# A change to a kernel

A Trainium2 kernel in raw Bass. Each change is traced through the code before it is run; then its result is given, and at the end why.

## The inputs

The reference program's inputs, by name, type and shape:

~~~text
x: float32 [8, 100, 512]
ctx_1024: float32 [8, 722, 512]
mask_Bx1x1xS2_ik0: int32 [8, 1, 1, 722]
g_xattn: float32 [2]
g_ffn: float32 [2]
L0_xattn_Wq: float32 [512, 512]
L0_xattn_Wk: float32 [512, 512]
L0_xattn_Wv: float32 [512, 512]
L0_xattn_Wp: float32 [512, 512]
L0_xattn_bp: float32 [512]
L0_xattn_ln_g: float32 [32]
L0_xattn_ln_b: float32 [32]
L0_ffn_gate_weight: float32 [32, 512]
L0_ffn_e_score_correction_bias: float32 [32]
L0_ffn_experts_gate_up: float32 [32, 512, 512]
L0_ffn_experts_down: float32 [32, 512, 256]
L0_ffn_shared_gate_w: float32 [512, 512]
L0_ffn_shared_up_w: float32 [512, 512]
L0_ffn_shared_down_w: float32 [512, 512]
L1_xattn_Wq: float32 [512, 512]
L1_xattn_bq: float32 [512]
L1_xattn_Wk: float32 [512, 512]
L1_xattn_bk: float32 [512]
L1_xattn_Wv: float32 [512, 512]
L1_xattn_bv: float32 [512]
L1_xattn_Wo: float32 [512, 512]
L1_xattn_bo: float32 [512]
L1_ffn_w_router: float32 [8, 512]
L1_ffn_w_gate: float32 [1024, 512]
L1_ffn_w_down: float32 [8, 512, 1024]
~~~

## The kernel

This version passes the check below. Parts that the changes do not touch are left out, as marked.

~~~python
from contextlib import ExitStack
import concourse.bass as bass
from concourse import mybir
F32 = mybir.dt.float32
F32R = mybir.dt.float32r
I32 = mybir.dt.int32
ALU = mybir.AluOpType
ACT = mybir.ActivationFunctionType
AX = mybir.AxisListType.X
P = 128
B, SQ, SK, D = 8, 100, 722, 512
NT = B * SQ
NK = D // P
H = 16
HD = D // H
GH = P // HD
NG = H // GH
# ... lines 18 to 20 left out
KOFF = 512 - KHALF[0]
LN_EPS = 1e-5
L0_SCALE = 8.0 / HD
L1_SCALE = float(1.0 / (HD ** 0.5))
NEG = 1e9
E0, I0, TOP0, GRP0, TOPG0 = 32, 256, 6, 8, 4
MB0 = (NT * TOP0 + E0 * (P - 1)) // P
W0_SCALE = 2.5
E1, HID1, TOP1 = 8, 1024, 2
NI1 = HID1 // P
CAP1 = -(-NT * 5 // (E1 * 4))
C_LNG, C_LNB, C_BK, C_BQ, C_BV, C_GX, C_GF = 0, 1, 2, 6, 10, 14, 16
NCOLS = 18
PRIMED = 1
def prime(eng, *sems):
    for s in sems:
        eng.sem_inc(s, PRIMED)
class Chain:
    def __init__(self, eng, sem):
        self.eng, self.sem, self.n = eng, sem, 0
    def step(self, ins):
        self.n += 1
        ins.then_inc(self.sem, 1)
        self.eng.wait_ge(self.sem, self.n)
# ... lines 45 to 48 left out
def project_context(nc, sem, A, S):
    with ExitStack() as ctx:
        sb = lambda name, shape, dt=F32: ctx.enter_context(nc.sbuf_tensor(name, shape, dt))
# ... lines 52 to 60 left out
        mask_raw = sb("mask_raw", [P, SK], I32)
# ... lines 62 to 67 left out
        kst = [[sb(f"kst{L}_{part}", [P, SK], F32R) for part in "hl"] for L in range(2)]
# ... lines 69 to 73 left out
        row = slice(KOFF, KOFF + SK)
# ... lines 75 to 95 left out
        def _(sp):
            prime(sp, *k_stored, *v_stored)
            for i, n in enumerate(w_names):
# ... lines 99 to 103 left out
            with sp.Fori(0, B // 2) as it:
                for par in range(2):
                    n = it * 2 + par
                    sp.wait_ge(k1f_done, n * NK + PRIMED)
                    sp.dma_start(mask_raw[:], A["mask"][bass.ds(n, 1), :].broadcast_to([P, SK])).then_inc(mask_in, 16)
# ... lines 109 to 126 left out
        def _(pe):
            prime(pe, v_done)
            def product(out, wt, k, cols, first, last):
                wh, wl, xh, xl = wt
                nc.tensor.matmul(out, wh, xh, start=first, stop=False)
# ... lines 132 to 174 left out
        def _(act):
            prime(act, ln_done, *hi_done)
            for i, n in enumerate(w_names):
# ... lines 178 to 185 left out
            with act.Fori(0, B // 2) as it:
                for par in range(2):
# ... lines 188 to 190 left out
                    for m in range(NK):
                        r = n * NK + m
                        act.wait_ge(k0_done, r + 1)
                        nc.scalar.activation(sq[:], psK[0][:, row], ACT.Square).then_inc(sq_done, 1)
# ... lines 195 to 197 left out
                        nc.scalar.activation(lnv[:], psR[:, row], ACT.Ln, bias=S["eps"][:, 0:1]).then_inc(ln_done, 1)
# ... lines 199 to 205 left out
        def _(pool):
            prime(pool, *lo_done)
# ... lines 208 to 223 left out
        def _(dve):
            prime(dve, k0n_done, k1f_done, *v_copied)
            link = Chain(dve, dch).step
            dve.wait_ge(w_in[0], 16)
            heads = w_raw[:, 0].rearrange("p c (h d) -> p (c h) d", d=HD)
            link(nc.vector.tensor_reduce(w_mean[:], heads, axis=AX, op=ALU.add))
            link(nc.vector.tensor_scalar(w_mean[:], w_mean[:], 1.0 / HD, None, ALU.mult))
            nc.vector.tensor_tensor(heads, heads, w_mean[:].unsqueeze(2).broadcast_to([P, NK * H, HD]), ALU.subtract).then_inc(w_hid, 1)
            for i, n in enumerate(w_names):
                dve.wait_ge(w_hid, i + 2)
                nc.vector.tensor_tensor(w_lo[n][:], w_raw[:, i % 2], w_hi[n][:], ALU.subtract).then_inc(w_ready, 1)
            with dve.Fori(0, B // 2) as it:
                for par in range(2):
# ... lines 237 to 240 left out
                    for m in range(NK):
# ... lines 242 to 251 left out
                        nc.vector.tensor_tensor(k0n[:], psK[0][:, row], lnv[:], ALU.mult).then_inc(k0n_done, 1)
# ... lines 253 to 255 left out
                        nc.vector.tensor_scalar(k0f[:], k0n[:], S["cols"][:, C_LNG:C_LNG + 1], S["cols"][:, C_LNB:C_LNB + 1],
                                                ALU.mult, ALU.add).then_inc(k0f_done, 1)
                        dve.wait_ge(k1_done, r + 1)
                        dve.wait_ge(lo_done[1], r + PRIMED)
                        nc.vector.scalar_tensor_tensor(k1f[:], psK[1][:, row], S["cols"][:, C_BK + m:C_BK + m + 1], keep[:],
                                                       ALU.add, ALU.mult).then_inc(k1f_done, 1)
                        v_out(3 * m + 2)
def norm_and_transpose(nc, sem, tag, S, T, ps_t):
# ... lines 264 to 268 left out
    def vector(dve, link):
# ... lines 270 to 276 left out
        nc.vector.tensor_scalar(var, mv[:, :, 1], LN_EPS, None, ALU.add).then_inc(mv_done, 1)
# ... lines 278 to 280 left out
        link(nc.vector.tensor_tensor(t, y, y, ALU.mult))
        link(nc.vector.tensor_tensor(t, t, var, ALU.mult))
        link(nc.vector.tensor_scalar(t, t, -0.5, 1.5, ALU.mult, ALU.add))
        link(nc.vector.tensor_tensor(t, t, y, ALU.mult))
        for b in range(B):
            nc.vector.tensor_scalar(xn[:, b, :], x[:, b, :], mv[:, b, 0:1], t[:, b:b + 1], ALU.subtract, ALU.mult).then_inc(xn_done, 1)
# ... lines 287 to 306 left out
def norm_tiles(sb):
    return {"xn": sb("xn", [SQ, B, D]), "xT": sb("xT", [P, NK, NT]), "st": sb("bn_st", [SQ, B, 6]),
            "mv": sb("bn_mv", [SQ, B, 2]), "rs": sb("bn_rs", [SQ, 4 * B])}
def queries(nc, sem, L, A, S):
    HALF = NT // 2
    tag = f"q{L}"
    with ExitStack() as ctx:
        sb = lambda name, shape, dt=F32: ctx.enter_context(nc.sbuf_tensor(f"{tag}_{name}", shape, dt))
        ps = lambda name, shape: ctx.enter_context(nc.psum_tensor(f"{tag}_{name}", shape, F32))
# ... lines 316 to 335 left out
        def _(sp):
            sp.dma_start(wq[:], A[f"wT_q{L}"].rearrange("(c p) n -> p c n", p=P)).then_inc(w_in, 16)
            for i, (m, h) in enumerate(steps):
                sp.wait_ge(lo_done, i + 1)
                sp.wait_ge(hi_done, i + 1)
                for part, t in enumerate((q_hi, q_lo)):
# ... lines 342 to 345 left out
        def _(pe):
# ... lines 347 to 354 left out
            for i, (m, h) in enumerate(steps):
# ... lines 356 to 364 left out
        def _(act):
# ... lines 366 to 383 left out
        def _(dve):
            link = Chain(dve, dch).step
            dve.wait_ge(w_in, 16)
            if L == 0:
                heads = wq[:].rearrange("p c (h d) -> p (c h) d", d=HD)
                link(nc.vector.tensor_reduce(w_mean[:], heads, axis=AX, op=ALU.add))
                link(nc.vector.tensor_scalar(w_mean[:], w_mean[:], 1.0 / HD, None, ALU.mult))
                link(nc.vector.tensor_scalar(gb[:], S["cols"][:, C_LNG:C_LNB + 1], L0_SCALE, None, ALU.mult))
                nc.vector.tensor_tensor(heads, heads, w_mean[:].unsqueeze(2).broadcast_to([P, NK * H, HD]), ALU.subtract).then_inc(w_done, 1)
# ... lines 393 to 395 left out
            for i, (m, h) in enumerate(steps):
# ... lines 397 to 399 left out
                if L == 0:
                    dve.wait_ge(rstd_done, i + 1)
                    link(nc.vector.tensor_tensor(qn[:, i % 2], ps_q[i % 2][:, 0:HALF], lnv[:, i % 2], ALU.mult))
                    nc.vector.tensor_scalar(qf[:, i % 2], qn[:, i % 2], gb[:, 0:1], gb[:, 1:2], ALU.mult, ALU.add).then_inc(qf_done, 1)
                else:
                    dve.wait_ge(q_done, i + 1)
                    nc.vector.tensor_scalar(qf[:, i % 2], ps_q[i % 2][:, 0:HALF], S["cols"][:, C_BQ + m:C_BQ + m + 1], -L1_SCALE,
                                            ALU.add, ALU.mult).then_inc(qf_done, 1)
# ... lines 408 to 411 left out
def attention(nc, sem, L, A, S):
    tag = f"a{L}"
    with ExitStack() as ctx:
        sb = lambda name, shape, dt=F32: ctx.enter_context(nc.sbuf_tensor(f"{tag}_{name}", shape, dt))
        ps = lambda name, shape: ctx.enter_context(nc.psum_tensor(f"{tag}_{name}", shape, F32))
        k_st = [sb(f"k_st{i}", [3 * HD, GH, SK], F32R) for i in range(NG)]
        q_st = [sb(f"q_st{i}", [3 * HD, GH, SQ], F32R) for i in range(NG)]
# ... lines 419 to 422 left out
        mask_raw = sb("mask_raw", [SQ, SK], I32) if L else None
# ... lines 424 to 426 left out
        rsum = sb("rsum", [SQ, 2, GH])
        rinv = sb("rinv", [SQ, GH])
# ... lines 429 to 433 left out
        row = slice(KOFF, KOFF + SK)
# ... lines 435 to 447 left out
        def bodies(eng, body):
            body(0, first=True)
# ... lines 450 to 453 left out
        def _(sp):
            with sp.Fori(0, B) as b:
                if L:
                    sp.wait_ge(mask_done, b + PRIMED)
                    sp.dma_start(mask_raw[:], A["mask"][bass.ds(b, 1), :].broadcast_to([SQ, SK])).then_inc(mask_in, 16)
                for g in range(NG):
                    sp.wait_ge(rt_done[g], b + PRIMED)
                    for quad, (qp, kp) in enumerate(((0, 0), (0, 1), (1, 0))):
                        rows = slice(quad * HD, (quad + 1) * HD)
                        sp.dma_start(q_st[g][rows].bitcast(F32), S["Q"][qp, g * P:(g + 1) * P, bass.ds(b * SQ, SQ)]
# ... lines 464 to 470 left out
        def _(pe):
            prime(pe, *rt_done)
            def body(b, first=False, last=False):
                def scores(i):
                    n, g = b * H + i, i % H // GH
                    if i % GH == 0:
                        pe.wait_ge(loaded[g], (b + i // H + 1) * 16 * LOADS)
                    if not (first and i < 2):
                        pe.wait_ge(max_done if L else exp_done, n - 1)
                    for col, w, at in key_halves():
                        ins = nc.tensor.matmul(psS[i % 2][0:SQ, at:at + w], q_st[g][:, i % GH, :],
                                               k_st[g][:, i % GH, col:col + w], start=True, stop=True)
# ... lines 483 to 492 left out
                def values(i):
                    n, g, j = b * H + i, i % H // GH, i % GH
                    pe.wait_ge(tv_out, n + 1 + PRIMED)
                    pe.wait_ge(ts_out, n + 1 + PRIMED)
                    if j == 0 and not (first and g < 2):
                        pe.wait_ge(normed, b * NG + (i // GH - 1))
# ... lines 499 to 506 left out
                if first:
                    scores(0)
                    scores(1)
                for i in range(H):
# ... lines 511 to 513 left out
                    if not (first and i == 0):
                        values(i - 1)
                    if i % GH == 1 and not (first and i == 1):
                        sums_transpose(i // GH - 1)
# ... lines 518 to 523 left out
        def _(act):
            prime(act, ts_out)
            def body(b, first=False, last=False):
                def second_part(i):
                    n = b * H + i
                    act.wait_ge(t_done, n + 1)
                    if not (first and i < 2):
                        act.wait_ge(pv_done, n - 1)
                    nc.scalar.copy(probT[i % 2][:, CV * SQ:], psT[1][:, 0:(KC - CV) * SQ]).then_inc(ts_out, 1)
                for i in range(H):
                    n, g = b * H + i, i // GH
                    act.wait_ge(max_done, n + 1)
                    if not (first and i < 2):
                        act.wait_ge(t_done, n - 1)
                    if i % GH == 0 and not (first and g < 2):
                        act.wait_ge(rinv_done, b * NG + (g - 1))
                    src = scored[i % 4][:] if L else psS[i % 2][0:SQ, row]
                    nc.scalar.activation(prob[i % 2][:, 0:SK], src, ACT.Exp, bias=nmax[:, i % 4:i % 4 + 1], scale=-1.0 if L else 1.0,
                                         accum_out=rsum[:, g % 2, i % GH:i % GH + 1]).then_inc(exp_done, 1)
                    if not (first and i == 0):
# ... lines 544 to 548 left out
        def _(dve):
            prime(dve, mask_done, tv_out)
            for t in prob:
                nc.vector.memset(t[:, SK:], 0.0).then_inc(zeroed, 1)
            def body(b, first=False, last=False):
                def mask(after):
# ... lines 555 to 557 left out
                    nc.vector.tensor_scalar(masked[:], mask_raw[:], 0.0, NEG, ALU.is_equal, ALU.mult).then_inc(mask_done, 1)
                    dve.wait_ge(mask_done, b + (after + 1 + PRIMED))
                def row_max(i):
                    n = b * H + i
                    dve.wait_ge(s_done, n + 1)
                    if not (first and i < 4):
                        dve.wait_ge(exp_done, n - 3)
                    out = nmax[:, i % 4:i % 4 + 1]
                    if L:
                        nc.vector.memset(wait_here[:, i % 2:i % 2 + 1], 0.0)
                        nc.vector.tensor_tensor_reduce(out=scored[i % 4][:], in0=psS[i % 2][0:SQ, row], in1=masked[:], scale=1.0,
                                                       scalar=3.0e38, op0=ALU.add, op1=ALU.min, accum_out=out).then_inc(max_done, 1)
                    else:
                        nc.vector.tensor_reduce(out, psS[i % 2][0:SQ, row], axis=AX, op=ALU.max, negate=True).then_inc(max_done, 1)
                def first_part(i):
                    n = b * H + i
                    dve.wait_ge(t_done, n + 1)
                    if not (first and i < 2):
                        dve.wait_ge(pv_done, n - 1)
                    nc.vector.tensor_copy(probT[i % 2][:, 0:CV * SQ], psT[0][:, 0:CV * SQ]).then_inc(tv_out, 1)
                def reciprocal_sums(g):
                    G = b * NG + g
                    dve.wait_ge(exp_done, b * H + (g + 1) * GH)
                    nc.vector.reciprocal(rinv[:], rsum[:, g % 2, :]).then_inc(rinv_done, 1)
                    dve.wait_ge(rinv_done, G + 1)
                    nc.vector.tensor_copy(rep[:].rearrange("p (h d) -> p h d", h=GH),
                                          rinv[:].unsqueeze(2).broadcast_to([SQ, GH, HD])).then_inc(rep_done, 1)
                def normalise(g):
# ... lines 586 to 589 left out
                    out = S["attnT"][:, g % NG, bass.ds(b * SQ + g // NG * SQ, SQ)]
                    nc.vector.tensor_tensor(out, psO[g % 2][:, 0:SQ], rinvT[:], ALU.mult).then_inc(normed, 1)
                if first:
# ... lines 593 to 596 left out
                for i in range(H):
# ... lines 598 to 602 left out
                    if i % GH == GH - 1:
                        reciprocal_sums(i // GH)
                    if i % GH == 2 and not (first and i == 2):
                        normalise(i // GH - 1)
# ... lines 607 to 609 left out
            if L:
                dve.wait_ge(normed, B * NG)
                for k in range(NK):
                    nc.vector.tensor_scalar(S["attnT"][:, k, :], S["attnT"][:, k, :], S["cols"][:, C_BV + k:C_BV + k + 1], None, ALU.add)\
                        .then_inc(bv_done, 1)
def output(nc, sem, L, A, S):
    tag = f"o{L}"
    with ExitStack() as ctx:
        sb = lambda name, shape, dt=F32: ctx.enter_context(nc.sbuf_tensor(f"{tag}_{name}", shape, dt))
        wo, bias, t = sb("wo", [P, NK, D]), sb("bias", [SQ, D]), sb("t", [SQ, 2, D])
        psY = [ctx.enter_context(nc.psum_tensor(f"{tag}_y{i}", [P, 512], F32)) for i in range(B)]
# ... lines 621 to 623 left out
        def _(sp):
            sp.dma_start(wo[:], A[f"wT_o{L}"].rearrange("(c p) n -> p c n", p=P)).then_inc(w_in, 16)
            sp.dma_start(bias[:], A[f"bo{L}"].broadcast_to([SQ, D])).then_inc(w_in, 16)
        @block.tensor
        def _(pe):
            pe.wait_ge(w_in, 32)
            for b in range(B):
                for k in range(NK):
                    ins = nc.tensor.matmul(psY[b][0:SQ, :], S["attnT"][:, k, b * SQ:(b + 1) * SQ], wo[:, k, :], start=k == 0, stop=k == NK - 1)
                ins.then_inc(y_done, 1)
        @block.vector
        def _(dve):
            link = Chain(dve, dch).step
            dve.wait_ge(w_in, 32)
            for b in range(B):
                dve.wait_ge(y_done, b + 1)
                link(nc.vector.tensor_tensor(t[:, b % 2], psY[b][0:SQ, :], bias[:], ALU.add))
                nc.vector.scalar_tensor_tensor(S["x"][:, b, :], t[:, b % 2], S["gates"][0:SQ, L:L + 1], S["x"][:, b, :],
                                               ALU.mult, ALU.add).then_inc(x_done, 1)
            dve.wait_ge(x_done, B)
def top_k(nc, link, vals, n, k, mx, gt, eq, ca, cb, cnt, sel):
    for b in range(B):
        ins = nc.vector.max(mx[:, b, :], vals[:, b, :])
    link(ins)
    thr = mx[:, :, k - 1:k].broadcast_to([SQ, B, n])
    nc.vector.tensor_tensor(gt, vals, thr, ALU.is_gt)
    link(nc.vector.tensor_tensor(eq, vals, thr, ALU.is_equal))
    src, dst, d = eq, ca, 1
    while d < n:
        nc.vector.tensor_copy(dst[:, :, 0:d], src[:, :, 0:d])
        link(nc.vector.tensor_tensor(dst[:, :, d:n], src[:, :, d:n], src[:, :, 0:n - d], ALU.add))
        src, dst, d = dst, (cb if dst is ca else ca), 2 * d
    link(nc.vector.tensor_reduce(cnt, gt, axis=AX, op=ALU.add))
    link(nc.vector.tensor_tensor(dst, src, cnt.unsqueeze(2).broadcast_to([SQ, B, n]), ALU.add))
    link(nc.vector.scalar_tensor_tensor(dst, dst, float(k), eq, ALU.is_le, ALU.mult))
    link(nc.vector.tensor_tensor(sel, dst, gt, ALU.add))
def positions(nc, dve, link, sh, pos, tot, cnt_e, ps_pos, ps_tot):
    view = lambda t: t[0:SQ, 0:B * sh[2]].rearrange("p (b e) -> p b e", b=B)
    link(nc.vector.tensor_copy(pos, view(ps_pos)))
    link(nc.vector.tensor_copy(tot, view(ps_tot)))
    for b in range(1, B):
        link(nc.vector.tensor_tensor(pos[:, b:, :], pos[:, b:, :], tot[:, b - 1:b, :].broadcast_to([SQ, B - b, sh[2]]), ALU.add))
    link(nc.vector.tensor_reduce(cnt_e, tot.rearrange("p b e -> p e b"), axis=AX, op=ALU.add))
def blocks(eng, first, end, step):
    n = end - first
    with eng.Fori(0, n // 2) as it:
        for i in range(2):
            step(it * 2 + (first + i), it + (first + i) // 2, (first + i) % 2)
    if n % 2:
        step(end - 1, (end - 1) // 2, (end - 1) % 2)
def experts(nc, sem, L, A, S, out):
    tag = f"f{L}"
# ... lines 676 to 681 stand in the diff
    with ExitStack() as ctx:
        sb = lambda name, shape, dt=F32: ctx.enter_context(nc.sbuf_tensor(f"{tag}_{name}", shape, dt))
        bank = lambda name: ctx.enter_context(nc.psum_tensor(f"{tag}_{name}", [P, 512], F32))
        T = norm_tiles(sb)
        xT, xn = T["xT"], T["xn"]
        gate_w = sb("gate_w", [P, NK, E])
        sc, gt, eq, ca, cb, sel, pos, tot = (sb(n, sh) for n in ("sc", "gt", "eq", "ca", "cb", "sel", "pos", "tot"))
# ... lines 689 to 702 stand in the diff
        up_w = [sb(f"up_w{i}", [P, NK, UB * 512]) for i in range(2 - L)]
        dn_w = [sb(f"dn_w{i}", [P, HC, D]) for i in range(2)]
        sg = sb("sg", [P, I0]) if L == 0 else None
        hid = [sb(f"hid{i}", [P, HC * P]) for i in range(2)]
        hidT = [sb(f"hidT{i}", [P, HC, P]) for i in range(2)]
        yw = [sb(f"yw{i}", [P, D]) for i in range(2)]
        acc = sb("acc", [SQ, B, D])
        zero, wait_here = sb("zero", [P, D]), sb("wait_here", [1, 2])
        if L == 0:
            e_bias = sb("e_bias", [SQ, E0])
            sfc = sb("sfc", sh)
            gsc, gsel = sb("gsc", [SQ, B, GRP0]), sb("gsel", [SQ, B, GRP0])
# ... lines 715 to 730 stand in the diff
        hT_half, waited = sem(tag + "_hT_half"), sem(tag + "_waited")
        added = sem(tag + "_added")
        acc_in, x_done, stored = sem(tag + "_acc_in"), sem(tag + "_x"), sem(tag + "_stored")
        if L == 0:
            sh_in, sg_done, su_done, sh_done, shg_out, shy_done, shy_out = \
                (sem(f"{tag}_sh{n}") for n in ("in", "g", "u", "h", "go", "y", "yo"))
        n_vector, n_scalar, n_tensor, xT_done = norm_and_transpose(nc, sem, tag, S, T, [psX, psY])
# ... lines 738 to 740 left out
        def _(sp):
            sp.dma_start(gate_w[:], A[f"routerT{L}"].rearrange("(c p) n -> p c n", p=P)).then_inc(r_in, 16)
            if L == 0:
                sp.dma_start(e_bias[:], A["e_bias"].broadcast_to([SQ, E0])).then_inc(r_in, 16)
                sp.dma_start(sh_up[:], A["sh_up"]).then_inc(sh_in, 16)
# ... lines 746 to 751 stand in the diff
            sp.wait_ge(T["xn_done"], B)
            sp.dma_start(x_rows[0:NT, :].rearrange("(b t) d -> t b d", t=SQ), xn[:]).then_inc(x_stored, 16)
            if L:
                for b in range(B):
                    sp.dma_start(acc_rows[b * SQ:(b + 1) * SQ, :], zero[0:SQ, :]).then_inc(acc_set, 16)
            def expert(t):
                return sp.value_load(expert_i[0:1, bass.ds(t, 1)], min_val=0, max_val=E0 - 1) if L == 0 else t
            def load_up(e, i):
                sp.dma_start(up_w[i][:], A["gu"][e]).then_inc(up_in[i], 16)
            def load_dn(e, i):
# ... lines 762 to 777 stand in the diff
                    sp.wait_ge(up_done, t - 1)
                    load_up(e, i)
                sp.wait_ge(dn_done, t - 1)
                load_dn(e, i)
            blocks(sp, 2, NB, load)
            sp.wait_ge(scattered, 16 * NB)
            sp.dma_start(acc[:], acc_rows[0:NT, :].rearrange("(b t) d -> t b d", t=SQ)).then_inc(acc_in, 16)
# ... lines 785 to 790 left out
        def _(pe):
# ... lines 792 to 794 left out
            for b in range(B):
                for k in range(NK):
                    ins = nc.tensor.matmul(ps8[0:SQ, b * E:(b + 1) * E], xT[:, k, b * SQ:(b + 1) * SQ], gate_w[:, k, :],
                                           start=k == 0, stop=k == NK - 1)
            ins.then_inc(logit_done, 1)
            if L == 0:
                pe.wait_ge(sh_in, 32)
                for u, (j, h) in enumerate(sh_units):
# ... lines 803 to 812 left out
            nc.tensor.matmul(psX[0:SQ, 0:B * E], S["upto"][:], flat, start=True, stop=True)
            nc.tensor.matmul(psY[0:SQ, 0:B * E], S["ones"][:], flat, start=True, stop=True).then_inc(pos_done, 1)
            if L == 0:
                pe.wait_ge(sh_done, len(sh_units))
                for b in range(B):
                    if b >= 2:
                        pe.wait_ge(shy_out, b - 1)
                    for j in range(NK):
                        ins = nc.tensor.matmul(psU[b % 2][0:SQ, :], sh_h[:, j, b * SQ:(b + 1) * SQ], sh_dn[:, j, :],
# ... lines 822 to 833 stand in the diff
                for k in range(NK):
                    ins = nc.tensor.transpose(psX[:, k * P:(k + 1) * P], xg[i][:, k * P:(k + 1) * P], S["ident"][:])
                ins.then_inc(xtr_done, 1)
            def up(t, c, i):
                pe.wait_ge(xT_out, t + 1 + PRIMED)
                if L == 0:
                    pe.wait_ge(up_in[i], (c + 1) * 16)
                pe.wait_ge((h_done, silu_done)[L], t + PRIMED)
# ... lines 842 to 846 left out
            def h_transpose(t, c, i):
                pe.wait_ge((h_done, silu_done)[L], t + 1 + PRIMED)
# ... lines 849 to 851 left out
                ins.then_inc(htr_done, 1)
            def down(t, c, i):
                pe.wait_ge(hT_out, t + 1 + PRIMED)
                pe.wait_ge(dn_in[i], (c + 1) * 16)
                pe.wait_ge(yw_done, t + PRIMED)
# ... lines 857 to 880 stand in the diff
            prime(act, xT_out, hT_out, silu_done)
            n_scalar(act)
            act.wait_ge((logit_done, lm_done)[L], 1)
            if L == 0:
                nc.scalar.activation(sc[:], ps8[0:SQ, 0:B * E0].rearrange("p (b e) -> p b e", b=B), ACT.Exp, scale=-1.0).then_inc(exp_done, 1)
                for u, (j, h) in enumerate(sh_units):
# ... lines 887 to 895 left out
            else:
                nc.scalar.activation(sc[:], sc[:], ACT.Exp).then_inc(exp_done, 1)
            def x_out(t, c, i):
                act.wait_ge(xtr_done, t + 1)
                nc.scalar.copy(xgT[i][:].rearrange("p c t -> p (c t)"), psX[:]).then_inc(xT_out, 1)
            def step(t, c, i, x_too=True):
                act.wait_ge(up_done, t + 1)
                if L == 0:
                    act.wait_ge(h_done, t + PRIMED)
                    nc.scalar.activation(sg[:], psU[0][:, 0:I0], ACT.Silu).then_inc(silu_done, 1)
                else:
                    nc.scalar.activation(hid[i][:, 0:512], psU[0][:], ACT.Silu).then_inc(h_done, 1)
                    nc.scalar.activation(hid[i][:, 512:1024], psU[1][:], ACT.Silu).then_inc(silu_done, 1)
                if x_too:
                    x_out(t + 1, c + i, 1 - i)
                act.wait_ge(htr_done, t + 1)
                hT = hidT[i][:].rearrange("p c t -> p (c t)")
                if L == 0:
                    nc.scalar.copy(hT, psH[0][:, 0:HC * P]).then_inc(hT_out, 1)
                else:
                    nc.scalar.copy(hT[:, 0:512], psH[0][:]).then_inc(hT_half, 1)
                    nc.scalar.copy(hT[:, 512:1024], psH[1][:]).then_inc(hT_out, 1)
            x_out(0, 0, 0)
            blocks(act, 0, NB - 1, step)
            step(NB - 1, (NB - 1) // 2, (NB - 1) % 2, x_too=False)
        @block.gpsimd
        def _(pool):
            prime(pool, added, waited)
            nc.gpsimd.memset(zero[:], 0.0).then_inc(zeroed, 1)
            if L == 0:
                for u, (j, h) in enumerate(sh_units):
# ... lines 927 to 934 stand in the diff
                    pool.wait_ge(xtr_done, t - 1)
                pool.wait_ge(waited, t + PRIMED)
                nc.gpsimd.tensor_tensor(wait_here[:, 0:1], zero[0:1, 0:1], zero[0:1, 0:1], ALU.add).then_inc(waited, 1)
                nc.gpsimd.indirect_dma_start(xg[i][:], None, x_rows[:, :], bass.IndirectOffsetOnAxis(ap=g_row[i][:, 0:1], axis=0))\
                    .then_inc(gathered[i], 16)
            def scatter(t, c, i):
                pool.wait_ge(yw_done, t + 1 + PRIMED)
# ... lines 942 to 944 left out
                nc.gpsimd.tensor_tensor(wait_here[:, 1:2], zero[0:1, 0:1], zero[0:1, 0:1], ALU.add).then_inc(added, 1)
                nc.gpsimd.indirect_dma_start(acc_rows[:, :], bass.IndirectOffsetOnAxis(ap=s_row[i][:, 0:1], axis=0), yw[i][:], None,
                                             compute_op=ALU.add).then_inc(scattered, 16)
            def step(t, c, i, gather_too=True):
                if gather_too:
                    gather(t + 2, c + 1, i)
# ... lines 951 to 971 stand in the diff
                link(nc.vector.tensor_scalar(sc[:], sc[:], 1.0, None, ALU.add))
                link(nc.vector.reciprocal(sc[:], sc[:]))
                link(nc.vector.tensor_tensor(sfc[:], sc[:], e_bias[:].unsqueeze(1).broadcast_to(sh), ALU.add))
                gs = E0 // GRP0
                link(nc.vector.tensor_reduce(gsc[:], sfc[:].rearrange("p b (g s) -> p b g s", s=gs), axis=AX, op=ALU.max))
                g8 = lambda t: t[:, :, 0:GRP0]
                top_k(nc, link, gsc[:], GRP0, TOPG0, mx, g8(gt), g8(eq), g8(ca), g8(cb), cnt[:], gsel[:])
                by_group = sfc[:].rearrange("p b (g s) -> p (b g) s", s=gs)
                link(nc.vector.tensor_tensor(by_group, by_group, gsel[:].rearrange("p b g -> p (b g)").unsqueeze(2)
                                             .broadcast_to([SQ, B * GRP0, gs]), ALU.mult))
                top_k(nc, link, sfc[:], E0, TOP0, mx, gt[:], eq[:], ca[:], cb[:], cnt[:], sel[:])
            else:
                dve.wait_ge(logit_done, 1)
                link(nc.vector.tensor_copy(sc[:], ps8[0:SQ, 0:B * E1].rearrange("p (b e) -> p b e", b=B)))
                link(nc.vector.tensor_reduce(cnt[:], sc[:], axis=AX, op=ALU.max))
                nc.vector.tensor_tensor(sc[:], sc[:], cnt[:].unsqueeze(2).broadcast_to(sh), ALU.subtract).then_inc(lm_done, 1)
                dve.wait_ge(exp_done, 1)
                link(nc.vector.tensor_reduce(cnt[:], sc[:], axis=AX, op=ALU.add))
                link(nc.vector.reciprocal(cnt[:], cnt[:]))
                link(nc.vector.tensor_tensor(sc[:], sc[:], cnt[:].unsqueeze(2).broadcast_to(sh), ALU.mult))
                top_k(nc, link, sc[:], E1, TOP1, mx, gt[:], eq[:], ca[:], cb[:], cnt[:], sel[:])
            nc.vector.tensor_copy(gt[:], sel[:]).then_inc(sel_done, 1)
            dve.wait_ge(pos_done, 1)
# ... lines 995 to 1008 stand in the diff
                link(nc.vector.tensor_scalar(nblk[:], cnt_e[:], 0.0, None, ALU.is_gt))
                for j in range(1, -(-NT // P)):
                    link(nc.vector.scalar_tensor_tensor(nblk[:], cnt_e[:], float(j * P), nblk[:], ALU.is_gt, ALU.add))
                src, dst, d = nblk, base, 1
                while d < E:
                    nc.vector.tensor_copy(dst[:, 0:d], src[:, 0:d])
                    link(nc.vector.tensor_tensor(dst[:, d:], src[:, d:], src[:, 0:E - d], ALU.add))
                    src, dst, d = dst, (base2 if dst is base else base), 2 * d
                first = dst
                link(nc.vector.tensor_tensor(oh2[:], bno, ones_b(src[:]), ALU.is_ge))
                link(nc.vector.tensor_tensor(first[:], src[:], nblk[:], ALU.subtract))
                link(nc.vector.tensor_tensor(oh[:], bno, ones_b(first[:]), ALU.is_ge))
                link(nc.vector.tensor_tensor(oh[:], oh[:], oh2[:], ALU.subtract))
# ... lines 1022 to 1078 stand in the diff
                nc.vector.scalar_tensor_tensor(S["x"][:, b, :], acc[:, b, :], S["gates"][0:SQ, 2 + L:3 + L], S["x"][:, b, :],
                                               ALU.mult, ALU.add).then_inc(x_done, 1)
            dve.wait_ge(x_done, B)
# ... lines 1082 to 1088 stand in the diff
            sp.dma_start(S["cols"][:], A["cols"]).then_inc(c_in, 16)
            sp.dma_start(S["x"][:], A["x"].rearrange("b t d -> t b d")).then_inc(x_in, 16)
            sp.wait_ge(x_in, 16)
        @block.scalar
        def _(act):
# ... lines 1094 to 1097 left out
        def _(dve):
# ... lines 1099 to 1104 left out
            for j in range(GH):
                nc.vector.memset(S["head_mean"][j * HD:(j + 1) * HD, j * HD:(j + 1) * HD], 1.0 / HD).then_inc(c_done, 1)
        @block.gpsimd
        def _(pool):
            pool.wait_ge(z_done, 4)
            nc.gpsimd.affine_select(out=S["ident"][:], in_=S["ident"][:], compare_op=ALU.not_equal, fill=1.0, base=0,
# ... lines 1111 to 1128 stand in the diff
        layer_sems = []
        def sem(name):
            layer_sems.append(nc.alloc_semaphore(name=name))
            return layer_sems[-1]
        dram = lambda name, shape, dt: nc.dram_tensor(name, shape, dt, kind="Internal").ap()
        S = {
            "x": sb("x_sb", [SQ, B, D]), "cols": sb("cols_sb", [P, NCOLS]), "gates": sb("gates", [P, 4]),
            "ident": sb("ident", [P, P]), "head_mean": sb("head_mean", [P, P]), "eps": sb("eps", [P, 1]),
            "ones": sb("ones", [SQ, SQ]), "upto": sb("upto", [SQ, SQ]), "attnT": sb("attnT", [P, NK, NT]),
            "K": [dram(f"scr_k{L}", [2, D, B, SK], F32) for L in range(2)],
# ... lines 1139 to 1145 stand in the diff
        for L in range(2):
            queries(nc, sem, L, A, S)
            attention(nc, sem, L, A, S)
            output(nc, sem, L, A, S)
            experts(nc, sem, L, A, S, out)
# ... lines 1151 to 1154 left out
def lay_out(i):
# ... lines 1156 to 1162 left out
    for L in range(2):
# ... lines 1164 to 1168 left out
    a["cols"] = np.concatenate([np.tile(i["L0_xattn_ln_g"], GH)[:, None], np.tile(i["L0_xattn_ln_b"], GH)[:, None],
                                col(i["L1_xattn_bk"]), col(i["L1_xattn_bq"]), col(i["L1_xattn_bv"]),
                                np.tile(i["g_xattn"], (P, 1)), np.tile(i["g_ffn"], (P, 1))], axis=1)
# ... lines 1172 to 1179 left out
    a["wd1"] = i["L1_ffn_w_down"].reshape(E1, D, NI1, P).transpose(0, 3, 2, 1)
# ... lines 1181 to 1191 left out
~~~

## The check

Each version is built for the chip and then run in the instruction-level simulator with its race detector on. The run must end, and the outputs must be finite and agree with the reference within bounds. A version can fail by a data race, a semaphore race, a deadlock, NaN or inf, wrong values, a read of memory that it has not written, or a refusal by the build. The simulator fills memory that was never written with NaN and refuses most reads of bytes that still belong to an earlier tile. The race detector takes semaphore waits and drains, with what follows from them, as order. Queue order serves between TensorE's matmuls and transposes, except in the row-tile case below; on another engine it does not order a compute instruction's write after an earlier compute instruction's read, whatever the distance. It also counts as data races, when nothing orders them, two engines on one PSUM bank and 32-partition quadrant, reads included; two matmuls from different row tiles of one tiling mode into one bank and quadrant; and two Pool instructions in which different Q7 cores both read or both write the same 16 partitions, the cores being counted from each operand's start partition. A wait on an engine's compute instruction covers its earlier compute instructions. Most reads of SBUF or PSUM bytes last written under another tensor's name are refused, padding included.

## Change 1, to the kernel above

~~~diff
--- before.py
+++ after.py
@@ -676,6 +676,8 @@
     HALF = NT // 2
     E = (E0, E1)[L]
     NB = (MB0, E1)[L]
+    TOP = (TOP0, TOP1)[L]
+    FIRST = 2
     HC = (I0 // P, NI1)[L]
     UB = (1, 2)[L]
     sh = [SQ, B, E]
@@ -689,14 +691,15 @@
         mx, cnt = sb("mx", [SQ, B, 8]), sb("cnt", [SQ, B])
         cnt_e, nblk, base, base2 = (sb(n, [SQ, E]) for n in ("cnt_e", "nblk", "base", "base2"))
         block_no, oh, oh2 = sb("block_no", [SQ, NB]), sb("oh", [SQ, NB, E]), sb("oh2", [SQ, NB, E])
-        block_at = sb("block_at", [SQ, NB])
         expert_f, expert_i = sb("expert_f", [SQ, NB]), sb("expert_i", [SQ, NB], I32)
-        slot_w = sb("slot_w", [SQ, B, 2, E])
-        picked = sb("picked", [SQ, B * 2, E])
-        tok = [sb(f"tok{i}", [SQ, B, 4]) for i in range(2)]
-        onehot = [sb(f"onehot{i}", [SQ, B, P]) for i in range(2)]
-        info = sb("info", [P, NB, 3])
-        row_f, row_i = sb("row_f", [P, 1]), sb("row_i", [P, NB], I32)
+        slot = sb("slot", sh)
+        slot8 = sb("slot8", [SQ, B, 8])
+        is_slot = sb("is_slot", [SQ, B, TOP, E])
+        entry = sb("entry", [SQ, B, TOP, 2])
+        unused, at_f = sb("unused", [SQ, B, TOP]), sb("at_f", [SQ, B, TOP])
+        at_row = sb("at_row", [SQ, B * TOP], I32)
+        empty = sb("empty", [P, NB, 2])
+        info = sb("info", [P, NB, 2])
         g_row, s_row = ([sb(f"{n}{i}", [P, 1], I32) for i in range(2)] for n in ("g_row", "s_row"))
         xg = [sb(f"xg{i}", [P, D]) for i in range(2)]
         xgT = [sb(f"xgT{i}", [P, NK, P]) for i in range(2)]
@@ -715,16 +718,17 @@
             sh_up, sh_dn = sb("sh_up", [P, NK, 4 * I0]), sb("sh_dn", [P, NK, D])
             sh_g, sh_u = sb("sh_g", [P, 2, HALF]), sb("sh_u", [P, 2, HALF])
             sh_h = sb("sh_h", [P, NK, NT])
-        x_rows, acc_rows = S["x_rows"], S["acc_rows"]
-        psX, psI, psY = bank("x"), bank("i"), bank("y")
+        x_rows, acc_rows, table = S["x_rows"], S["acc_rows"], S["table"][L]
+        row_of = info[:].bitcast(I32)
+        psX, psY = bank("x"), bank("y")
         psU, psH = [bank(f"u{i}") for i in range(2)], [bank(f"h{i}") for i in range(2)]
         ps8 = bank("r")
         r_in, dch = sem(tag + "_r_in"), sem(tag + "_dch")
         logit_done, exp_done, sel_done, pos_done, lm_done, base_done = (sem(f"{tag}_{n}") for n in ("logit", "exp", "sel", "pos", "lm", "base"))
         up_in, dn_in = ([sem(f"{tag}_{n}{i}") for i in range(2)] for n in ("up_in", "dn_in"))
         x_stored, acc_set, zeroed = sem(tag + "_x_stored"), sem(tag + "_acc_set"), sem(tag + "_zeroed")
-        picked_done, tok_done, onehot_done = sem(tag + "_picked"), sem(tag + "_tok"), sem(tag + "_onehot")
-        ids_done, info_done, row_done, idx_done = (sem(f"{tag}_{n}") for n in ("ids", "info", "row", "idx"))
+        empty_done, filled, entry_done = sem(tag + "_empty"), sem(tag + "_filled"), sem(tag + "_entry")
+        entered, info_in, idx_done = sem(tag + "_entered"), [sem(f"{tag}_info{i}") for i in range(2)], sem(tag + "_idx")
         gathered, scattered = [sem(f"{tag}_gath{i}") for i in range(2)], sem(tag + "_scat")
         xtr_done, xT_out, up_done, silu_done, h_done = (sem(f"{tag}_{n}") for n in ("xtr", "xTo", "up", "silu", "h"))
         htr_done, hT_out, dn_done, yw_done = (sem(f"{tag}_{n}") for n in ("htr", "hTo", "dn", "yw"))
@@ -746,6 +750,8 @@
                 sp.dma_start(sh_dn[:], A["sh_dn"]).then_inc(sh_in, 16)
             else:
                 sp.dma_start(up_w[0][:], A["wgT1"].rearrange("(c p) n -> p c n", p=P)).then_inc(up_in[0], 16)
+            sp.wait_ge(empty_done, 2)
+            sp.dma_start(table[0:NB * P, :].rearrange("(t p) c -> p t c", p=P), empty[:]).then_inc(filled, 16)
             sp.wait_ge(zeroed, 1)
             sp.dma_start(x_rows[NT:NT + P, :], zero[:]).then_inc(x_stored, 16)
             sp.dma_start(acc_rows[NT:NT + P, :], zero[:]).then_inc(acc_set, 16)
@@ -762,16 +768,18 @@
                 sp.dma_start(dn_w[i][:], A[("dn", "wd1")[L]][e]).then_inc(dn_in[i], 16)
             if L == 0:
                 sp.wait_ge(base_done, 1)
-                for t in range(2):
-                    e = expert(t)
+            for t in range(2):
+                e = expert(t)
+                if L == 0:
                     load_up(e, t)
-                    load_dn(e, t)
+                load_dn(e, t)
+            sp.wait_ge(entered, 16 * B * TOP)
+            for i, (t0, t1) in enumerate(((0, FIRST), (FIRST, NB))):
+                sp.dma_start(info[:, t0:t1, :], table[t0 * P:t1 * P, :].rearrange("(t p) c -> p t c", p=P)).then_inc(info_in[i], 16)
+            if L == 0:
                 for b in range(B):
                     sp.wait_ge(shy_out, b + 1)
                     sp.dma_start(acc_rows[b * SQ:(b + 1) * SQ, :], acc[:, b, :]).then_inc(acc_set, 16)
-            else:
-                for t in range(2):
-                    load_dn(t, t)
             def load(t, c, i):
                 e = expert(t)
                 if L == 0:
@@ -822,12 +830,6 @@
                                                start=j == 0, stop=j == NK - 1)
                     ins.then_inc(shy_done, 1)
                 pe.wait_ge(shy_out, B)
-            def ids(t, c, i):
-                pe.wait_ge(onehot_done, t + 1)
-                pe.wait_ge(info_done, t + PRIMED)
-                for b in range(B):
-                    ins = nc.tensor.matmul(psI[:, 0:3], onehot[i][:, b, :], tok[i][:, b, 1:4], start=b == 0, stop=b == B - 1)
-                ins.then_inc(ids_done, 1)
             def x_transpose(t, c, i):
                 pe.wait_ge(gathered[i], (c + 1) * 16)
                 pe.wait_ge(xT_out, t + PRIMED)
@@ -857,24 +859,19 @@
                 for j in range(HC):
                     ins = nc.tensor.matmul(psY[:], hidT[i][:, j, :], dn_w[i][:, j, :], start=j == 0, stop=j == HC - 1)
                 ins.then_inc(dn_done, 1)
-            def step(t, c, i, first=False, ids_too=True, x_too=True):
+            def step(t, c, i, first=False, x_too=True):
                 up(t, c, i)
-                if ids_too:
-                    ids(t + 2, c + 1, i)
+                if x_too:
+                    x_transpose(t + 1, c + i, 1 - i)
                 if not first:
                     down(t - 1, c + i - 1, 1 - i)
-                if x_too:
-                    x_transpose(t + 1, c + i, 1 - i)
                 h_transpose(t, c, i)
             if L:
                 pe.wait_ge(up_in[0], 16)
-            ids(0, 0, 0)
-            ids(1, 0, 1)
             x_transpose(0, 0, 0)
             step(0, 0, 0, first=True)
-            blocks(pe, 1, NB - 2, step)
-            step(NB - 2, (NB - 2) // 2, NB % 2, ids_too=False)
-            step(NB - 1, (NB - 1) // 2, (NB - 1) % 2, ids_too=False, x_too=False)
+            blocks(pe, 1, NB - 1, step)
+            step(NB - 1, (NB - 1) // 2, (NB - 1) % 2, x_too=False)
             down(NB - 1, (NB - 1) // 2, (NB - 1) % 2)
         @block.scalar
         def _(act):
@@ -927,8 +924,14 @@
                     pool.wait_ge(shg_out, u + 1)
                     pool.wait_ge(lm_done, u + 1)
                     nc.gpsimd.tensor_tensor(sh_h[:, j, h * HALF:(h + 1) * HALF], sh_g[:, u % 2], sh_u[:, u % 2], ALU.mult).then_inc(sh_done, 1)
+            pool.wait_ge(filled, 16)
+            pool.wait_ge(entry_done, 3)
+            for b in range(B):
+                for k in range(TOP):
+                    j = b * TOP + k
+                    nc.gpsimd.indirect_dma_start(table[:, :], bass.IndirectOffsetOnAxis(ap=at_row[:, j:j + 1], axis=0), entry[:, b, k, :], None)\
+                        .then_inc(entered, 16)
             pool.wait_ge(x_stored, 32)
-            pool.wait_ge(acc_set, 16 * (B + 1))
             def gather(t, c, i):
                 pool.wait_ge(idx_done, t + 1)
                 if not isinstance(t, int):
@@ -951,21 +954,19 @@
                 scatter(t, c, i)
             gather(0, 0, 0)
             gather(1, 0, 1)
+            pool.wait_ge(acc_set, 16 * (B + 1))
             step(0, 0, 0)
             blocks(pool, 1, NB - 2, step)
             for t in (NB - 2, NB - 1):
                 scatter(t, t // 2, t % 2)
         @block.vector
         def _(dve):
-            prime(dve, info_done, yw_done, h_done)
+            prime(dve, yw_done, h_done)
             link = Chain(dve, dch).step
             n_vector(dve, link)
             link(nc.vector.tensor_copy(block_no[:], S["iota"][0:SQ, 0:NB]))
-            nc.vector.tensor_scalar(block_at[:], block_no[:], float(P), None, ALU.mult)
-            for t in tok:
-                nc.vector.tensor_copy(t[:, :, 2:3], S["token"][:].unsqueeze(2))
-                ins = nc.vector.memset(t[:, :, 3:4], 1.0)
-            link(ins)
+            nc.vector.memset(empty[:, :, 0:1], 0.0).then_inc(empty_done, 1)
+            nc.vector.tensor_copy(empty[:].bitcast(I32)[:, :, 1:2], S["spare"][:, 0:1].unsqueeze(1).broadcast_to([P, NB, 1])).then_inc(empty_done, 1)
             if L == 0:
                 dve.wait_ge(exp_done, 1)
                 dve.wait_ge(r_in, 32)
@@ -995,14 +996,13 @@
             positions(nc, dve, link, sh, pos[:], tot[:], cnt_e[:], psX, psY)
             if L:
                 link(nc.vector.scalar_tensor_tensor(sel[:], pos[:], float(CAP1), sel[:], ALU.is_le, ALU.mult))
-            weight = slot_w[:, :, 1, :]
             link(nc.vector.tensor_tensor(sc[:], sel[:], sc[:], ALU.mult))
             link(nc.vector.tensor_reduce(cnt[:], sc[:], axis=AX, op=ALU.add))
             link(nc.vector.tensor_scalar(cnt[:], cnt[:], (1e-20, 1e-6)[L], None, ALU.add))
             link(nc.vector.reciprocal(cnt[:], cnt[:]))
             if L == 0:
                 link(nc.vector.tensor_scalar(cnt[:], cnt[:], W0_SCALE, None, ALU.mult))
-            link(nc.vector.tensor_tensor(weight, sc[:], cnt[:].unsqueeze(2).broadcast_to(sh), ALU.mult))
+            link(nc.vector.tensor_tensor(sc[:], sc[:], cnt[:].unsqueeze(2).broadcast_to(sh), ALU.mult))
             ones_b = lambda t: t.unsqueeze(1).broadcast_to([SQ, NB, E])
             bno = block_no[:].unsqueeze(2).broadcast_to([SQ, NB, E])
             if L == 0:
@@ -1022,57 +1022,53 @@
                 link(nc.vector.tensor_tensor(oh2[:], oh[:], ones_b(S["iota"][0:SQ, 0:E]), ALU.mult))
                 link(nc.vector.tensor_reduce(expert_f[:], oh2[:], axis=AX, op=ALU.add))
                 nc.vector.tensor_copy(expert_i[:], expert_f[:]).then_inc(base_done, 1)
+                first_block = first[:].unsqueeze(1).broadcast_to(sh)
             else:
-                first = base
-                link(nc.vector.tensor_copy(first[:], S["iota"][0:SQ, 0:E]))
-                link(nc.vector.tensor_tensor(oh[:], bno, ones_b(first[:]), ALU.is_equal))
-            link(nc.vector.scalar_tensor_tensor(pos[:], first[:].unsqueeze(1).broadcast_to(sh), float(P), pos[:], ALU.mult, ALU.add))
-            link(nc.vector.tensor_tensor(slot_w[:, :, 0, :], pos[:], sel[:], ALU.mult))
-            def slots(t, c, i):
-                nc.vector.tensor_tensor(picked[:], slot_w[:].rearrange("p b s e -> p (b s) e"),
-                                        oh[:, bass.ds(t, 1), :].broadcast_to([SQ, B * 2, E]), ALU.mult).then_inc(picked_done, 1)
-                dve.wait_ge(picked_done, t + 1)
-                nc.vector.tensor_reduce(tok[i][:, :, 0:2], picked[:].rearrange("p (b s) e -> p b s e", s=2), axis=AX, op=ALU.add)\
-                    .then_inc(tok_done, 1)
-                dve.wait_ge(tok_done, t + 1)
-                nc.vector.scalar_tensor_tensor(onehot[i][:], S["iota1"][0:SQ, :].unsqueeze(1).broadcast_to([SQ, B, P]),
-                                               block_at[:, bass.ds(t, 1)], tok[i][:, :, 0:1].broadcast_to([SQ, B, P]),
-                                               ALU.add, ALU.is_equal).then_inc(onehot_done, 1)
+                first_block = S["iota"][0:SQ, 0:E].unsqueeze(1).broadcast_to(sh)
+            link(nc.vector.scalar_tensor_tensor(pos[:], first_block, float(P), pos[:], ALU.mult, ALU.add))
+            link(nc.vector.tensor_tensor(slot[:], pos[:], sel[:], ALU.mult))
+            for b in range(B):
+                ins = nc.vector.max(slot8[:, b, :], slot[:, b, :])
+            link(ins)
+            big = [SQ, B, TOP, E]
+            link(nc.vector.tensor_tensor(is_slot[:], slot[:].unsqueeze(2).broadcast_to(big),
+                                         slot8[:, :, 0:TOP].unsqueeze(3).broadcast_to(big), ALU.is_equal))
+            link(nc.vector.tensor_tensor(is_slot[:], is_slot[:], sc[:].unsqueeze(2).broadcast_to(big), ALU.mult))
+            nc.vector.tensor_reduce(entry[:, :, :, 0], is_slot[:], axis=AX, op=ALU.add).then_inc(entry_done, 1)
+            nc.vector.tensor_copy(entry[:].bitcast(I32)[:, :, :, 1], S["token"][:].unsqueeze(2).broadcast_to([SQ, B, TOP])).then_inc(entry_done, 1)
+            for k in range(TOP):
+                ins = nc.vector.tensor_scalar(unused[:, :, k:k + 1], S["token"][:].unsqueeze(2), float(NB * P + k * NT + 1), None, ALU.add)
+            link(ins)
+            link(nc.vector.scalar_tensor_tensor(unused[:], slot8[:, :, 0:TOP], 0.0, unused[:], ALU.is_equal, ALU.mult))
+            link(nc.vector.tensor_tensor(at_f[:], unused[:], slot8[:, :, 0:TOP], ALU.add))
+            nc.vector.tensor_scalar(at_row[:], at_f[:].rearrange("p b k -> p (b k)"), -1.0, None, ALU.add).then_inc(entry_done, 1)
             def rows(t, c, i):
-                dve.wait_ge(ids_done, t + 1)
-                nc.vector.tensor_copy(info[:, bass.ds(t, 1), :], psI[:, 0:3].unsqueeze(1)).then_inc(info_done, 1)
-                dve.wait_ge(info_done, t + 1 + PRIMED)
-                nc.vector.scalar_tensor_tensor(row_f[:], info[:, bass.ds(t, 1), 2], S["spare"][:, 1:2], info[:, bass.ds(t, 1), 1],
-                                               ALU.mult, ALU.add).then_inc(row_done, 1)
-                dve.wait_ge(row_done, t + 1)
-                nc.vector.tensor_scalar(row_i[:, bass.ds(t, 1)], row_f[:], S["spare"][:, 0:1], None, ALU.add)
-                nc.vector.tensor_scalar(g_row[i][:], row_f[:], S["spare"][:, 0:1], None, ALU.add).then_inc(idx_done, 1)
+                nc.vector.tensor_copy(g_row[i][:], row_of[:, bass.ds(t, 1), 1]).then_inc(idx_done, 1)
             def hidden(t, c, i):
                 dve.wait_ge(silu_done, t + 1 + PRIMED)
                 nc.vector.tensor_tensor(hid[i][:], sg[:], psU[0][:, I0:2 * I0], ALU.mult).then_inc(h_done, 1)
             def weighted(t, c, i):
                 dve.wait_ge(dn_done, t + 1)
                 dve.wait_ge(added, t + PRIMED)
-                nc.vector.tensor_copy(s_row[i][:], row_i[:, bass.ds(t, 1)])
+                nc.vector.tensor_copy(s_row[i][:], row_of[:, bass.ds(t, 1), 1])
                 nc.vector.tensor_scalar(yw[i][:], psY[:], info[:, bass.ds(t, 1), 0], None, ALU.mult).then_inc(yw_done, 1)
-            def step(t, c, i, first=False, rows_too=True, slots_too=True):
+            def step(t, c, i, first=False, rows_too=True):
                 if L == 0:
                     hidden(t, c, i)
                 if rows_too:
+                    if not first:
+                        dve.wait_ge(xT_out, t + 1 + PRIMED)
                     rows(t + 2, c + 1, i)
                 if not first:
                     weighted(t - 1, c + i - 1, 1 - i)
-                if slots_too:
-                    slots(t + 3, c + 1 + i, 1 - i)
-            slots(0, 0, 0)
+            dve.wait_ge(info_in[0], 16)
             rows(0, 0, 0)
-            slots(1, 0, 1)
             rows(1, 0, 1)
-            slots(2, 1, 0)
+            dve.wait_ge(info_in[1], 16)
             step(0, 0, 0, first=True)
-            blocks(dve, 1, NB - 3, step)
-            for t in (NB - 3, NB - 2, NB - 1):
-                step(t, t // 2, t % 2, rows_too=t < NB - 2, slots_too=False)
+            blocks(dve, 1, NB - 2, step)
+            for t in (NB - 2, NB - 1):
+                step(t, t // 2, t % 2, rows_too=False)
             weighted(NB - 1, (NB - 1) // 2, (NB - 1) % 2)
             dve.wait_ge(acc_in, 16)
             for b in range(B):
@@ -1082,7 +1078,7 @@
 def setup(nc, sem, A, S):
     x_in, c_in, g_done = sem("st_x_in"), sem("st_c_in"), sem("st_g")
     z_done, c_done, i_done = sem("st_z"), sem("st_c"), sem("st_i")
-    with (nc.sbuf_tensor("iota_i", [P, 2, P], I32) as iota_i, nc.sbuf_tensor("token_i", [P, B], I32) as token_i,
+    with (nc.sbuf_tensor("iota_i", [P, P], I32) as iota_i, nc.sbuf_tensor("token_i", [P, B], I32) as token_i,
           nc.sbuf_tensor("spare_i", [P, 1], I32) as spare_i, nc.Block() as block):
         @block.sync
         def _(sp):
@@ -1111,18 +1107,14 @@
                                     pattern=[[-1, P]], channel_multiplier=1).then_inc(c_done, 1)
             nc.gpsimd.affine_select(out=S["upto"][:], in_=S["upto"][:], compare_op=ALU.is_ge, fill=0.0, base=0,
                                     pattern=[[1, SQ]], channel_multiplier=-1).then_inc(c_done, 1)
-            nc.gpsimd.iota(iota_i[:, 0, :], pattern=[[1, P]], base=0, channel_multiplier=0).then_inc(i_done, 1)
-            nc.gpsimd.iota(iota_i[:, 1, :], pattern=[[1, P]], base=1, channel_multiplier=0).then_inc(i_done, 1)
+            nc.gpsimd.iota(iota_i[:], pattern=[[1, P]], base=0, channel_multiplier=0).then_inc(i_done, 1)
             nc.gpsimd.iota(token_i[:], pattern=[[SQ, B]], base=0, channel_multiplier=1).then_inc(i_done, 1)
             nc.gpsimd.iota(spare_i[:], pattern=[[1, 1]], base=NT, channel_multiplier=1).then_inc(i_done, 1)
-            pool.wait_ge(i_done, 4)
-            nc.gpsimd.tensor_copy(S["iota"][:], iota_i[:, 0, :]).then_inc(c_done, 1)
-            nc.gpsimd.tensor_copy(S["iota1"][:], iota_i[:, 1, :]).then_inc(c_done, 1)
+            pool.wait_ge(i_done, 3)
+            nc.gpsimd.tensor_copy(S["iota"][:], iota_i[:]).then_inc(c_done, 1)
             nc.gpsimd.tensor_copy(S["token"][:], token_i[0:SQ, :]).then_inc(c_done, 1)
-            nc.gpsimd.tensor_copy(S["spare"][:, 0:1], spare_i[:]).then_inc(i_done, 1)
-            pool.wait_ge(i_done, 5)
-            nc.gpsimd.tensor_scalar(S["spare"][:, 1:2], S["spare"][:, 0:1], -1.0, 0.0, ALU.mult, ALU.add).then_inc(c_done, 1)
-            pool.wait_ge(c_done, 6 + GH)
+            nc.gpsimd.tensor_copy(S["spare"][:], spare_i[:]).then_inc(c_done, 1)
+            pool.wait_ge(c_done, 5 + GH)
 def build(nc, A, out):
     with ExitStack() as ctx:
         sb = lambda name, shape, dt=F32: ctx.enter_context(nc.sbuf_tensor(name, shape, dt))
@@ -1139,7 +1131,8 @@
             "V": [dram(f"scr_v{L}", [B, SK, D], F32) for L in range(2)],
             "Q": dram("scr_q", [2, D, NT], F32),
             "x_rows": dram("scr_x", [NT + P, D], F32), "acc_rows": dram("scr_acc", [NT + P, D], F32),
-            "iota": sb("iota", [P, P]), "iota1": sb("iota1", [P, P]), "token": sb("token", [SQ, B]), "spare": sb("spare", [P, 2]),
+            "table": [dram(f"scr_table{L}", [(MB0, E1)[L] * P + (TOP0, TOP1)[L] * NT, 2], F32) for L in range(2)],
+            "iota": sb("iota", [P, P]), "token": sb("token", [SQ, B]), "spare": sb("spare", [P, 1]),
         }
         setup(nc, sem, A, S)
         project_context(nc, sem, A, S)
~~~

### Trace

1. The diff, hunk by hunk.
 - TOP and FIRST are added.
 - `block_at`, `slot_w`, `picked`, `tok`, `onehot`, `row_f` and `row_i` go. `slot`, `slot8`, `is_slot`, `entry`, `unused`, `at_f`, `at_row` and `empty` come, and `info` becomes [P, NB, 2].
 - Bank `psI` goes, along with its semaphores. `empty_done`, `filled`, `entry_done`, `entered` and `info_in[0..1]` come.
 - SP fills the DRAM `table`, waits on `entered` and loads `info` in two parts.
 - PE loses `ids`, and `x_transpose(t+1)` now precedes `down(t-1)`.
 - Pool issues B*TOP scatters into `table`. Its `acc_set` wait moves after two gathers.
 - DVE builds entries, and `rows` shrinks to one copy into `g_row[i]`. A wait on `xT_out` guards it unless `first`.
 - Setup drops `iota1` and the negated spare column and changes its counts. `build` adds the tables.

2. Setup counts. `i_done` receives three iotas (`iota_i`, `token_i`, `spare_i`) and the wait is 3. `c_done` receives GH memsets, two affine_selects and three copies, which is 5 + GH and matches the wait. `spare` is read only in column 0, which the copy writes.

3. Sizes. MB0 = (4800 + 4064)//128 = 69, so the filled part of table 0 has 8832 rows. The highest unused row is 8832 + 5*800 + 799 = 13631, and the table has 8832 + 4800 = 13632 rows. For L = 1 the highest is 1024 + 800 + 799 = 2623 of 2624. SBUF for L = 0: `is_slot` costs 6144 bytes per partition, while `onehot` alone freed 8192, so space shrinks. One PSUM bank is released.

4. Are the entries right? `slot` holds a 1-based position plus first_block*128, or 0. `max` gives eight values from 32 or 8 elements, and TOP is 6 or 2. Selected slots in a row are distinct, so each `is_slot` picks one expert. A dropped slot is 0 and matches only entries whose `sc` is 0, since `sc` was multiplied by `sel`; its weight is 0. Its row becomes NB*P + k*NT + token, unique across k and tokens. Weight (F32) and token (I32 through bitcast) occupy separate words. The DMA moves bytes, so the integer survives; `row_of` reads it as I32.

5. Operand legality. `is_slot` uses three free dims with zero-step broadcasts, all in SBUF on VectorE. The Trainium skill's vector operand page describes tensor_tensor as taking three 3-D patterns, and its SBUF page has the partition carried apart from the step pairs, so these fit. `row_of` is a view of SBUF `info`.

6. Is `table` ordered? SP waits `empty_done` 2, which covers both halves of `empty`, then fills. Pool waits `filled` 16 and `entry_done` 3 (reduce, copy, `at_row`). It issues 48 scatters for L = 0 and 16 for L = 1, making `entered` 768 and 256, exactly what SP waits for before reading. The scatters are not ordered among themselves, and per the Trainium skill's DMA page nothing orders DMAs across engines. Their real rows are disjoint, so only a detector that takes the whole table per scatter would object; the printed lines cannot settle that.

7. Could the early phase deadlock? SP waits `entered` before `shy_out`. Pool's scatters depend on DVE and its earlier sh loop, whose SP loads were issued already. DVE's printed preparation does not wait on `shy_out`. PE `x_transpose(0)` needs `gathered[0]`, which needs `idx_done` 1, then `info_in[0]`, then `entered`. Pool issued the scatters before the gather. The chain ends.

8. PE reorder, middle trip t = 5. `x_transpose(6)` needs gather(6), issued in Pool step(4) after Pool's scatter(3). That needs `yw_done` for 3 from DVE step(4), which needs down(3) in PE step(4), already passed. `psX` is guarded by `xT_out`. The new order holds no cycle.

9. What ordered the `g_row` overwrite, and what does now? Gather t's indirect DMA reads `g_row[t%2]`, and `rows(t+2)` rewrites it. Formerly rows waited `ids_done` ≥ t+3, and PE's `ids(t+2)` came after `x_transpose(t)`, which waited `gathered`. That wait has gone with `ids`. The replacement, `dve.wait_ge(xT_out, t + 1 + PRIMED)`, means x_out(t) is done, so PE saw gather(t) complete. For DVE step t = 1 the threshold is 3: gather(1) is complete and `g_row[1]` is free. At t = NB-3 it serves too.

10. And t = 0? The wait sits under `if not first:`, and `step(0, 0, 0, first=True)` calls `rows(2, 1, 0)`, writing `g_row[0]`. For L = 0, `hidden(0)` runs first and waits `silu_done` ≥ 2. That follows ACT's Silu, `up_done` 1, `xT_out` 2, `xtr_done` 1 and `gathered[0]` 16, so it is ordered.

11. For L = 1, `hidden` is skipped. DVE's sequence is:
 - wait `info_in[0]` 16
 - `rows(0)` writes `g_row[0]`, `idx_done` 1
 - `rows(1)` writes `g_row[1]`, `idx_done` 2
 - wait `info_in[1]` 16
 - `rows(2)` writes `g_row[0]`, `idx_done` 3

 Does `info_in[1]` imply gather(0)? SP issues that load after `entered` 256, with no wait on `gathered`. Pool waits `idx_done` ≥ 1 and then issues the gather reading `g_row[0]`. Nothing DVE has waited for follows that read. The write can meet the DMA's read, or even precede it, and tokens of block 2 could be gathered as block 0.

12. Other places. `s_row` sits behind `added`, whose deciding scatter lines are left out. `info` is read only after both `info_in` waits from step(0) on, and `rows(0)` and `rows(1)` touch only columns 0 and 1, covered by FIRST = 2. Moving the `acc_set` wait is harmless, because gathers read `x_rows` and the scatters come after it.

13. Weighing. Numbers, counts and space hold. The missing order on `g_row[0]` in layer 1 exists on every schedule, because no wait chain connects gather(0)'s read to DVE's third `rows`. The detector should report a data race there; wrong rows would be only a timing-dependent consequence. Unordered table scatters, if flagged at all, fall in the same class.

Verdict before the run: it fails with a data race (chance of passing: 5 in 100).

### Result

The version failed with a data race.

~~~text
RaceCondition: Single-core race (core 0)
WRITE(f1_g_row0) without proper synchronization with prior op READ(f1_g_row0) that updates f1_gath0 to 16, but this WRITE only waited on f1_gath0 >= 0 since its last clear or decrement (128 increments before that are not counted).
Prior Instruction I-8663 :  PL DMACopy out=[dt.float32@f1_xg0_set:[[512, 128], [1, 512]]] in=[dt.float32@scr_x_set:[[512, 928], [1, 512]], dt.int32@f1_g_row0_set:[[1, 128], [1, 1]], R[Pool_last_index_8661]] queue=qPoolDynamic mode=Copy oob_is_err=True cce_op=AluOpType.bypass single_packet=False ant_dge_precooked=False  update:S[f1_gath0]+=16
Current Instruction I-8921 : DVE TensorCopy wait:S[f1_info1]>=16 out=[dt.int32@f1_g_row0_set:[[1, 128], [1, 1]]] in=[dt.int32@f1_info_set+5:[[16, 128], [2, 1]]]  update:S[f1_idx]++1
~~~

## Trying a fix

Step 11 found it: I-8921 is `rows(2, 1, 0)`, waiting on `f1_info1` >= 16 and overwriting `f1_g_row0` while gather(0), I-8663, may still read it. `if not first:` drops the needed `xT_out` wait; restoring it before `rows` also covers `xg[0]`, since integer-t `gather(2)` skips `xtr_done`.

~~~diff
--- before.py
+++ after.py
@@ -1057,6 +1057,5 @@
                     hidden(t, c, i)
                 if rows_too:
-                    if not first:
-                        dve.wait_ge(xT_out, t + 1 + PRIMED)
+                    dve.wait_ge(xT_out, t + 1 + PRIMED)
                     rows(t + 2, c + 1, i)
                 if not first:
~~~

At t = 0 the threshold becomes 2: the primed 1 plus `x_out(0)`. That copy follows `xtr_done` 1, hence `gathered[0]` 16, so the read is over. No deadlock follows: `x_out(0)` needs only `rows(0)`, gather(0) and the first transpose, none behind `rows(2)`. No count or space changes. The remaining risk is a later layer 1 fault that this message hid; layer 0 uses the same code and was apparently passed, so success is likely. Chance of passing: 90 in 100.

The patched version passed the check.

The patched version passed, so the check finds the order sufficient; it was not run on a chip. The unconditional wait cures the fault. In layer 0 it repeats order that `hidden(0)` gave, and in layer 1 `rows(2)` can no longer overlap gather(0). The forecast's "`x_out(0)` needs only" is too narrow: gather(0) also waits for `x_stored` 32 and layer 1's PE for `up_in[0]` 16. Neither follows `rows(2)`.

## Why change 1 failed

The rule that decides the case is the race detector's, as the check states it: an overwrite on another engine has to be ordered after the earlier read by semaphore waits and drains, or what follows from them. Before the change, `dve.wait_ge(ids_done, t + 1)` gave that order on the peeled trip too, since `ids(2)` followed `x_transpose(0)` on PE. The Trainium skill's overview page calls unsynchronised access by independent engines a real hazard, so a chip could gather the rows of block 2 as block 0. 

On a chip. This was not run.

The trace in hindsight. Step 11 decided it, and step 10 rightly separated layer 0 from layer 1 through `hidden`. Recounted and found to hold: the scatters give 48*16 = 768 and 16*16 = 256, and table 0 has 8832 + 4800 = 13632 rows. Step 6 left open whether unordered scatters into `table` would be flagged. They also stand in the patched version, so the check accepts them, while a chip stays unsettled by that pass. Step 5 leaned on a brief page entry about 3-D patterns; the pass shows that the build accepts the operand. Step 12 left `added` resting partly on left-out lines. The trace followed only `g_row[0]`; the same missing wait had also guarded `xg[0]` in layer 1, as the try adds.

To carry over. When a removed stage also carried the wait that freed a double-buffered index tile, check the first reuse of each slot in every layer variant, including the peeled `first=True` trip, against the completion of the indirect DMA that reads it.
